# A change to a kernel

A Trainium2 kernel in Tile. Each change is traced through the code before it is run; then its result is given, and at the end why.

## The reference

~~~python
import numpy as np
import jax
import jax.numpy as jnp
def _softmax(x, axis=-1):
    return jax.nn.softmax(x, axis=axis)
def _gelu(x):
    return jax.nn.gelu(x, approximate=True)
def _silu(x):
    return jax.nn.silu(x)
def _sigmoid(x):
    return jax.nn.sigmoid(x)
def _layernorm(x, axis=-1, eps=1e-05):
    m = jnp.mean(x, axis=axis, keepdims=True)
    v = jnp.var(x, axis=axis, keepdims=True)
    return (x - m) / jnp.sqrt(v + eps)
def _scatter_add(tgt, idx, src, axis=0):
    return tgt.at[idx].add(src)
def _segment_sum(src, seg, n):
    return jax.ops.segment_sum(src, seg, n)
kernel_name = 'mk_adaln_d1_jaxref_r4_85f897'
def setup_inputs(seed: int=0):
    np.random.seed(seed)
    _w = jnp.asarray
    def _L0_attn_setup():
        import jax, jax.numpy as jnp
        import numpy as np
        import math
        B, T, D_IN, D_OUT = (2, 512, 1024, 1024)
        N_HEADS, N_KV = (32, 8)
        HEAD_DIM = D_OUT // N_HEADS
        GROUP_SIZE = N_HEADS // N_KV
        ROPE_BASE = 500000.0
        CTX = 512
        def _rope_tables(head_dim, base, seq_len):
            inv_freq = 1.0 / base ** (jnp.arange(0, head_dim, 2, dtype=jnp.float32) / head_dim)
            t = jnp.arange(seq_len, dtype=jnp.float32)
            freqs = jnp.einsum('i,j->ij', t, inv_freq)
            return (jnp.cos(freqs), jnp.sin(freqs))
        def _apply_rope(x, cos, sin):
            x1, x2 = jnp.split(x, 2, axis=-1)
            c = cos[None, None]
            s = sin[None, None]
            return jnp.concatenate([x1 * c - x2 * s, x1 * s + x2 * c], axis=-1)
        key = jax.random.key(seed)
        ks = jax.random.split(key, 5)
        scale = 0.02
        return {'x': jax.random.normal(ks[0], (B, T, D_IN), dtype=jnp.float32), 'Wq': jax.random.normal(ks[1], (D_IN, D_OUT), dtype=jnp.float32) * scale, 'Wk': jax.random.normal(ks[2], (D_IN, N_KV * HEAD_DIM), dtype=jnp.float32) * scale, 'Wv': jax.random.normal(ks[3], (D_IN, N_KV * HEAD_DIM), dtype=jnp.float32) * scale, 'Wo': jax.random.normal(ks[4], (D_OUT, D_OUT), dtype=jnp.float32) * scale}
    _L0_attn_in = _L0_attn_setup()
    def _L0_ffn_setup():
        import jax, jax.numpy as jnp
        import numpy as np
        R = 16
        LORA_ALPHA = 16
        SCALING = LORA_ALPHA / R
        key = jax.random.key(seed)
        kx, kr, ka = jax.random.split(key, 3)
        B, S, D, DO, E = (4, 512, 1024, 1024, 8)
        x = jax.random.normal(kx, (B, S, D), dtype=jnp.float32)
        bound_r = 1.0 / np.sqrt(D)
        route_w = jax.random.uniform(kr, (E, D), jnp.float32, -bound_r, bound_r)
        bound_a = 1.0 / np.sqrt(D)
        A = jax.random.uniform(ka, (E, R, D), jnp.float32, -bound_a, bound_a)
        kb = jax.random.fold_in(key, 7)
        Bw = jax.random.normal(kb, (E, DO, R), dtype=jnp.float32) * 0.02
        return {'x': x, 'route_w': route_w, 'A': A, 'Bw': Bw}
    _L0_ffn_in = _L0_ffn_setup()
    _L0_c = _w((lambda *s: np.random.randn(*s).astype(np.float32) * 0.05)(1, 1024))
    _L0_wmod = _w((lambda *s: np.random.randn(*s).astype(np.float32) * 0.05)(1024, 6 * 1024) * 1024 ** (-0.5))
    _d = {'L0_attn_x': _L0_attn_in['x'], 'L0_attn_Wq': _L0_attn_in['Wq'], 'L0_attn_Wk': _L0_attn_in['Wk'], 'L0_attn_Wv': _L0_attn_in['Wv'], 'L0_attn_Wo': _L0_attn_in['Wo'], 'L0_ffn_route_w': _L0_ffn_in['route_w'], 'L0_ffn_A': _L0_ffn_in['A'], 'L0_ffn_Bw': _L0_ffn_in['Bw'], 'L0_c': _L0_c, 'L0_wmod': _L0_wmod}
    _x0 = _d['L0_attn_x']
    _d['L0_attn_x'] = jax.random.normal(jax.random.fold_in(jax.random.key(seed), 1), (1, 2048, 1024), dtype=_x0.dtype)
    del _x0
    return _d
def reference(L0_attn_x, L0_attn_Wq, L0_attn_Wk, L0_attn_Wv, L0_attn_Wo, L0_ffn_route_w, L0_ffn_A, L0_ffn_Bw, L0_c, L0_wmod):
    def _L0_attn_ref(x, Wq, Wk, Wv, Wo):
        import jax, jax.numpy as jnp
        import numpy as np
        import math
        B, T, D_IN, D_OUT = (2, 512, 1024, 1024)
        N_HEADS, N_KV = (32, 8)
        HEAD_DIM = D_OUT // N_HEADS
        GROUP_SIZE = N_HEADS // N_KV
        ROPE_BASE = 500000.0
        CTX = 512
        def _rope_tables(head_dim, base, seq_len):
            inv_freq = 1.0 / base ** (jnp.arange(0, head_dim, 2, dtype=jnp.float32) / head_dim)
            t = jnp.arange(seq_len, dtype=jnp.float32)
            freqs = jnp.einsum('i,j->ij', t, inv_freq)
            return (jnp.cos(freqs), jnp.sin(freqs))
        def _apply_rope(x, cos, sin):
            x1, x2 = jnp.split(x, 2, axis=-1)
            c = cos[None, None]
            s = sin[None, None]
            return jnp.concatenate([x1 * c - x2 * s, x1 * s + x2 * c], axis=-1)
        b, t, _ = x.shape
        cos, sin = _rope_tables(HEAD_DIM, ROPE_BASE, t)
        q = (x @ Wq).reshape(b, t, N_HEADS, HEAD_DIM).transpose(0, 2, 1, 3)
        k = (x @ Wk).reshape(b, t, N_KV, HEAD_DIM).transpose(0, 2, 1, 3)
        v = (x @ Wv).reshape(b, t, N_KV, HEAD_DIM).transpose(0, 2, 1, 3)
        q = _apply_rope(q, cos, sin)
        k = _apply_rope(k, cos, sin)
        k_h = jnp.repeat(k, GROUP_SIZE, axis=1)
        v_h = jnp.repeat(v, GROUP_SIZE, axis=1)
        scores = jnp.einsum('bhqd,bhkd->bhqk', q, k_h) / math.sqrt(HEAD_DIM)
        causal = jnp.triu(jnp.ones((t, t), dtype=bool), k=1)
        scores = jnp.where(causal[None, None], jnp.finfo(scores.dtype).min, scores)
        attn = jax.nn.softmax(scores, axis=-1)
        ctx = jnp.einsum('bhqk,bhkd->bhqd', attn, v_h)
        ctx = ctx.transpose(0, 2, 1, 3).reshape(b, t, D_OUT)
        return ctx @ Wo
    def _L0_ffn_ref(x, route_w, A, Bw):
        import jax, jax.numpy as jnp
        import numpy as np
        R = 16
        LORA_ALPHA = 16
        SCALING = LORA_ALPHA / R
        logits = jnp.einsum('bsd,ed->bse', x, route_w)
        topk_v, topk_idx = jax.lax.top_k(logits, 1)
        E = logits.shape[-1]
        route_weight = jax.nn.one_hot(topk_idx[..., 0], E, dtype=logits.dtype) * topk_v
        h = jnp.einsum('bsd,erd->bser', x, A)
        wh = route_weight[..., None] * h
        out = jnp.einsum('bser,eor->bso', wh, Bw) * SCALING
        return out
    x = L0_attn_x
    mod = (_silu(L0_c) @ L0_wmod).reshape(L0_c.shape[0], 6, 1, -1)
    sa, ca, ga, sb, cb, gb = (mod[:, 0], mod[:, 1], mod[:, 2], mod[:, 3], mod[:, 4], mod[:, 5])
    ga = (2 * (ga >= 0) - 1) * jnp.maximum(jnp.abs(ga), 0.25)
    gb = (2 * (gb >= 0) - 1) * jnp.maximum(jnp.abs(gb), 0.25)
    h = _layernorm(x, axis=-1) * (1 + ca) + sa
    x = x + ga * _L0_attn_ref(h, L0_attn_Wq, L0_attn_Wk, L0_attn_Wv, L0_attn_Wo)
    h = _layernorm(x, axis=-1) * (1 + cb) + sb
    x = x + gb * _L0_ffn_ref(h, L0_ffn_route_w, L0_ffn_A, L0_ffn_Bw)
    return x
_drawn_inputs = setup_inputs
def setup_inputs(seed=0):
    import zlib
    import numpy as np
    out = dict(_drawn_inputs(seed))
    spreads = {}
    factors = {'L0_attn_Wq': 8.0,
     'L0_attn_Wk': 8.0,
     'L0_attn_Wv': 8.0,
     'L0_attn_Wo': 8.0,
     'L0_ffn_route_w': 4.193,
     'L0_ffn_A': 3.624,
     'L0_ffn_Bw': 3.392,
     'L0_c': 3.087,
     'L0_wmod': 3.207}
    for name, (base, spread) in spreads.items():
        noise = np.random.default_rng([zlib.crc32(name.encode()), seed]).standard_normal(out[name].shape)
        drawn = base * np.exp(spread * noise) if base else spread * noise
        out[name] = jnp.asarray(drawn.astype(out[name].dtype))
    for name, factor in factors.items():
        out[name] = (out[name] * factor).astype(out[name].dtype)
    return out
~~~

## The kernel

This version passes the check below. Parts that the changes do not touch are left out, as marked.

~~~python
import math
from contextlib import ExitStack
import concourse.bass as bass
import concourse.tile as tile
from concourse import mybir
# ... lines 6 to 11 stand in the diff
PSUM = bass.MemoryType.PSUM
P = 128
T = 2048
D = 1024
NC = D // P
HD = 32
NG = 8
E, R = 8, 16
ER = E * R
QB = 512
NQB = T // QB
TB = 256
NTB = T // TB
EPS = 1e-5
MASKED = -3.0e38
ROPE_BASE = 500000.0
@with_exitstack
def adaln_block_kernel(
    ctx: ExitStack,
    tc: tile.TileContext,
    x: bass.AP,
    wq: bass.AP,
    wk: bass.AP,
    wv: bass.AP,
    wo: bass.AP,
    ar: bass.AP,
    bw: bass.AP,
    c: bass.AP,
    wmod: bass.AP,
    cos: bass.AP,
    sin: bass.AP,
    rot: bass.AP,
    out: bass.AP,
):
    nc = tc.nc
    const = ctx.enter_context(tc.tile_pool(name="const", bufs=1))
    qpool = ctx.enter_context(tc.tile_pool(name="qpool", bufs=1))
# ... lines 49 to 61 stand in the diff
    c_sb = const.tile([P, NC], F32, name="c_sb")
    nc.sync.dma_start(c_sb, c)
# ... lines 64 to 69 stand in the diff
    gates = {}
    def load_wmod(pool, i, half):
        parts = []
        for kp in range(NC // 2):
            w = pool.tile([P, 2, 512], F32, tag="wmod", name=f"wmod_{i}_{half}_{kp}")
            col = i * D + half * 512
            nc.sync.dma_start(
                w,
                wmod[kp * 2 * P : (kp + 1) * 2 * P, col : col + 512].rearrange(
                    "(k p) n -> p k n", p=P
                ),
# ... lines 81 to 114 stand in the diff
        nc.vector.tensor_scalar_add(sgn, sgn, -1.0)
        nc.vector.tensor_mul(dst, ps, sgn)
        nc.vector.scalar_tensor_tensor(dst, dst, 0.25, sgn, ALU.max, ALU.mult)
    def normalize(pool, xt, xn, name):
        stats = pool.tile([P, 2, 6], F32, tag="stats", name=f"stats_{name}")
        for h in range(2):
            nc.vector.bn_stats(stats[:, h, :], xt[:, h * 512 : (h + 1) * 512])
        mv = pool.tile([P, 2], F32, tag="mv", name=f"mv_{name}")
        nc.vector.bn_aggr(mv, stats)
        var = pool.tile([P, 1], F32, tag="var", name=f"var_{name}")
        nc.vector.tensor_scalar_add(var, mv[:, 1:2], EPS)
        std = pool.tile([P, 1], F32, tag="std", name=f"std_{name}")
        nc.scalar.activation(std, var, AF.Sqrt)
        r0 = pool.tile([P, 1], F32, tag="r0", name=f"r0_{name}")
        nc.vector.reciprocal(r0, std)
        t = pool.tile([P, 1], F32, tag="nt", name=f"nt_{name}")
        nc.vector.scalar_tensor_tensor(t, var, r0, r0, ALU.mult, ALU.mult)
        nc.vector.tensor_scalar(t, t, -0.5, 1.5, ALU.mult, ALU.add)
        rstd = pool.tile([P, 1], F32, tag="rstd", name=f"rstd_{name}")
        nc.vector.tensor_mul(rstd, r0, t)
        nc.vector.tensor_scalar(xn, xt, mv[:, 0:1], rstd, ALU.subtract, ALU.mult)
    def modulate(dst, ps, scale, shift, k):
        if k % 2 == 0:
            nc.scalar.activation(
                dst, ps, AF.Identity, bias=shift[:, k : k + 1], scale=scale[:, k : k + 1]
            )
        else:
            nc.vector.tensor_scalar(
                dst, ps, scale[:, k : k + 1], shift[:, k : k + 1], ALU.mult, ALU.add
            )
    q_t = [
        qpool.tile([P, T], F32, tag=f"q{g}", name=f"q{g}") for g in range(NG)
# ... lines 147 to 154 stand in the diff
            rot_sb = wp.tile([P, P], F32, name="rot_sb")
            nc.scalar.dma_start(rot_sb, rot)
            wv_sb = wp.tile([P, NC, NG * HD], F32, name="wv_sb")
            nc.scalar.dma_start(wv_sb, wv.rearrange("(k p) n -> p k n", p=P))
            wk_sb = wp.tile([P, NC, NG * HD], F32, name="wk_sb")
            nc.scalar.dma_start(wk_sb, wk.rearrange("(k p) n -> p k n", p=P))
            wq_sb = []
            for k in range(NC):
                w = wp.tile([P, D], F32, tag=f"wq{k}", name=f"wq{k}")
                nc.scalar.dma_start(w, wq[k * P : (k + 1) * P, :])
                wq_sb.append(w)
            with tc.tile_pool(name="m_w", bufs=4) as mp, tc.tile_pool(
                name="m_ps", bufs=2, space=PSUM
            ) as mps:
                for i in (0, 1):
                    for half in range(2):
                        mod_column_half(mp, mps, "mod", i, half)
            with tc.tile_pool(name="a_h", bufs=2) as hp, tc.tile_pool(
                name="a_t", bufs=3
            ) as tp, tc.tile_pool(name="a_pt", bufs=2, space=PSUM) as ps_t, tc.tile_pool(
                name="a_pm", bufs=3, space=PSUM
            ) as ps_m, tc.tile_pool(name="a_pr", bufs=2, space=PSUM) as ps_r:
                def norm_block(b):
                    h_t = hp.tile([P, NC, TB], F32, tag="h_t", name=f"h_t_{b}")
                    for s in range(TB // P):
                        row = b * TB + s * P
                        xt = xp.tile([P, D], F32, tag="xt", name=f"xt_{b}_{s}")
                        nc.sync.dma_start(xt, x[row : row + P, :])
                        normalize(sp, xt, xt, f"a_{b}_{s}")
                        for kh in range(2):
                            ps = ps_t.tile([P, 4, P], F32, tag="pt", name=f"pt_{b}_{s}_{kh}")
                            for j in range(4):
                                k = kh * 4 + j
                                nc.tensor.transpose(
                                    ps[:, j, :], xt[:, k * P : (k + 1) * P], ident
                                )
                            for j in range(4):
                                k = kh * 4 + j
                                modulate(
                                    h_t[:, k, s * P : (s + 1) * P], ps[:, j, :],
                                    mod_cols[1], mod_cols[0], k,
                                )
                    cs = tp.tile([P, 2, TB], F32, tag="cs", name=f"cs_{b}", bufs=2)
                    nc.sync.dma_start(cs[:, 0, :], cos[:, b * TB : (b + 1) * TB])
                    nc.sync.dma_start(cs[:, 1, :], sin[:, b * TB : (b + 1) * TB])
                    return h_t, cs
                def project_block(b, h_t, cs):
                    cols = slice(b * TB, (b + 1) * TB)
                    for s in range(TB // P):
                        ps = ps_m.tile([P, NG * HD], F32, tag="pm", name=f"pv_{b}_{s}")
                        for k in range(NC):
                            nc.tensor.matmul(
                                ps, h_t[:, k, s * P : (s + 1) * P], wv_sb[:, k, :],
# ... lines 208 to 214 stand in the diff
                        pr = ps_r.tile([P, TB], F32, tag="pr", name=f"pr_{name}")
                        nc.tensor.matmul(pr, rot_sb, u, start=True, stop=True)
                        nc.vector.tensor_add(dst, pr, tcos)
                    pending = None
                    for m in range(2 + NG):
                        ps = ps_m.tile([P, TB], F32, tag="pm", name=f"pq_{b}_{m}")
                        for k in range(NC):
                            w = (
                                wk_sb[:, k, m * P : (m + 1) * P]
                                if m < 2
                                else wq_sb[k][:, (m - 2) * P : (m - 1) * P]
                            )
                            nc.tensor.matmul(
                                ps, w, h_t[:, k, :], start=(k == 0), stop=(k == NC - 1)
                            )
                        u = tp.tile([P, TB], F32, tag="u", name=f"u_{b}_{m}")
                        nc.vector.tensor_mul(u, ps, cs[:, 1, :])
                        tcos = tp.tile([P, TB], F32, tag="tcos", name=f"tcos_{b}_{m}")
                        nc.vector.tensor_mul(tcos, ps, cs[:, 0, :])
                        if pending is not None:
                            finish(*pending)
                        dst = k_t[m] if m < 2 else q_t[m - 2]
                        pending = (u, tcos, dst[:, cols], f"{b}_{m}")
                    finish(*pending)
                ready = norm_block(0)
                for b in range(NTB):
                    nxt = norm_block(b + 1) if b + 1 < NTB else None
                    project_block(b, *ready)
                    ready = nxt
        gpool = ctx.enter_context(tc.tile_pool(name="gpool", bufs=1, side="right"))
# ... lines 245 to 395 stand in the diff
        name="c_s", bufs=4
    ) as sp, tc.tile_pool(name="c_pb", bufs=4, space=PSUM) as ps_b, tc.tile_pool(
        name="c_pt", bufs=2, space=PSUM
    ) as ps_t, tc.tile_pool(name="c_pa", bufs=2, space=PSUM) as ps_a:
        ar_sb = wp.tile([P, NC, ER + E], F32, name="ar_sb")
        bw_sb = wp.tile([P, D], F32, name="bw_sb")
        wo_sb = []
        for k in range(NC):
            w = wp.tile([P, D], F32, tag=f"wo{k}", name=f"wo{k}")
            nc.sync.dma_start(w, wo[k * P : (k + 1) * P, :])
            nc.vector.tensor_mul(w, w, gates[2])
            wo_sb.append(w)
        nc.scalar.dma_start(ar_sb, ar.rearrange("(k p) n -> p k n", p=P))
        nc.scalar.dma_start(bw_sb, bw)
        nc.vector.tensor_mul(bw_sb, bw_sb, gates[5])
        def attn_out(t):
            xt = xp.tile([P, D], F32, tag="xt", name=f"cx_{t}")
            nc.sync.dma_start(xt, x[t * P : (t + 1) * P, :])
            for nh in range(2):
                cols = slice(nh * 512, (nh + 1) * 512)
                ps = ps_b.tile([P, 512], F32, tag="pb", name=f"pw_{t}_{nh}")
                for k in range(NC):
                    nc.tensor.matmul(
                        ps, q_t[k][:, t * P : (t + 1) * P], wo_sb[k][:, cols],
                        start=(k == 0), stop=(k == NC - 1),
                    )
                nc.vector.tensor_add(xt[:, cols], ps, xt[:, cols])
            xn = np_.tile([P, D], F32, tag="xn", name=f"xn_{t}")
            normalize(sp, xt, xn, f"c_{t}")
            return xt, xn
        def feature_major(t, xn):
            h_t = np_.tile([P, NC, P], F32, tag="h_t", name=f"ch_{t}")
            for kh in range(2):
                ps = ps_t.tile([P, 4, P], F32, tag="pt", name=f"cpt_{t}_{kh}")
                for j in range(4):
                    k = kh * 4 + j
                    nc.tensor.transpose(ps[:, j, :], xn[:, k * P : (k + 1) * P], ident)
                for j in range(4):
                    k = kh * 4 + j
                    modulate(h_t[:, k, :], ps[:, j, :], mod_cols[4], mod_cols[3], k)
            return h_t
        def route(t, h_t):
            ps = ps_a.tile([P, ER + E], F32, tag="pa", name=f"pa_{t}")
            for k in range(NC):
                nc.tensor.matmul(
                    ps, h_t[:, k, :], ar_sb[:, k, :], start=(k == 0), stop=(k == NC - 1)
                )
            logits = ps[:, ER : ER + E]
            top = sp.tile([P, 1], F32, tag="top", name=f"top_{t}")
            nc.vector.tensor_reduce(top, logits, AX.X, ALU.max)
            key = sp.tile([P, E], F32, tag="key", name=f"key_{t}")
            nc.vector.scalar_tensor_tensor(key, logits, top, ramp, ALU.is_equal, ALU.mult)
            first = sp.tile([P, 1], F32, tag="first", name=f"first_{t}")
            nc.vector.tensor_reduce(first, key, AX.X, ALU.max)
            weight = sp.tile([P, E], F32, tag="weight", name=f"weight_{t}")
            nc.vector.tensor_scalar(weight, key, first, top, ALU.is_equal, ALU.mult)
            wh = sp.tile([P, E, R], F32, tag="wh", name=f"wh_{t}")
            nc.vector.tensor_mul(
                wh,
                ps[:, :ER].rearrange("p (e r) -> p e r", r=R),
                weight.unsqueeze(2).to_broadcast([P, E, R]),
            )
            return wh
        def low_rank_out(t, xt, wh):
            pt = ps_t.tile([P, 4, P], F32, tag="pt", name=f"pwh_{t}")
            nc.tensor.transpose(pt[:, 0, :], wh.rearrange("p e r -> p (e r)"), ident)
            wh_t = sp.tile([P, P], F32, tag="wh_t", name=f"wh_t_{t}")
            nc.scalar.copy(wh_t, pt[:, 0, :])
            ot = np_.tile([P, D], F32, tag="ot", name=f"ot_{t}")
            for nh in range(2):
                cols = slice(nh * 512, (nh + 1) * 512)
                ps = ps_b.tile([P, 512], F32, tag="pb", name=f"pf_{t}_{nh}")
                nc.tensor.matmul(ps, wh_t, bw_sb[:, cols], start=True, stop=True)
                nc.vector.tensor_add(ot[:, cols], ps, xt[:, cols])
            nc.sync.dma_start(out[t * P : (t + 1) * P, :], ot)
        nt = T // P
        x1, h2, whs = {}, {}, {}
        for s in range(nt + 2):
            if s < nt:
                x1[s] = attn_out(s)
            if 1 <= s <= nt:
# ... lines 477 to 479 left out
            if 1 <= s <= nt:
                whs[s - 1] = route(s - 1, h2[s - 1])
def kernel(**inputs):
# ... lines 483 to 486 left out
    a = given["L0_ffn_A"].reshape(ER, D).T
    bw = given["L0_ffn_Bw"].transpose(0, 2, 1).reshape(ER, D)
    power = np.arange(0, HD, 2, dtype=np.float32) / np.float32(HD)
    inv_freq = np.float32(1.0) / np.power(np.float32(ROPE_BASE), power)
    angle = inv_freq[:, None] * np.arange(T, dtype=np.float32)[None, :]
    rows = np.arange(P) % (HD // 2)
    rot = np.zeros((P, P), np.float32)
    for m in range(P):
        if m % HD < HD // 2:
            rot[m + HD // 2, m] = -1.0
        else:
            rot[m - HD // 2, m] = 1.0
    named = {
        "x": given["L0_attn_x"].reshape(T, D),
# ... lines 501 to 504 left out
        "ar": np.concatenate([a, given["L0_ffn_route_w"].T], axis=1),
        "bw": bw,
        "c": given["L0_c"].reshape(NC, P).T,
        "wmod": given["L0_wmod"],
        "cos": np.cos(angle)[rows],
        "sin": np.sin(angle)[rows],
# ... lines 511 to 514 left out
    for name, v in named.items():
        v = np.ascontiguousarray(v)
        arrays[f"in_{name}_dram"] = v
        args.append(
            nc.dram_tensor(
# ... lines 520 to 522 left out
    args.append(nc.dram_tensor("out_0_dram", (T, D), F32, kind="ExternalOutput").ap())
# ... lines 524 to 526 left out
    return r.results[0]["out_0_dram"].reshape(1, T, D)
~~~

## The check

Each version is built for the chip and then run in the instruction-level simulator with its race detector on. The run must end, and the outputs must be finite and agree with the reference within bounds. A version can fail by a data race, a semaphore race, a deadlock, NaN or inf, wrong values, a read of memory that it has not written, or a refusal by the build. The simulator fills memory that was never written with NaN and refuses most reads of bytes that still belong to an earlier tile. Tile gives a tile its slot at its first write; tiles of one tag take their slots in the order in which the code first writes them, while other ready work may be reordered; a deadlock over slots is found when the kernel is built.

## Change 1, to the kernel above

~~~diff
--- before.py
+++ after.py
@@ -6,6 +6,7 @@
 from concourse.masks import make_identity
 from concourse._compat import with_exitstack
 F32 = mybir.dt.float32
+BF16 = mybir.dt.bfloat16
 AF = mybir.ActivationFunctionType
 ALU = mybir.AluOpType
 AX = mybir.AxisListType
@@ -49,13 +50,11 @@
     ident = const.tile([P, P], F32, name="ident")
     make_identity(nc, ident)
     causal = const.tile([P, 2, P], F32, name="causal")
-    causal_t = const.tile([P, 2, P], F32, name="causal_t")
-    for mask, step in ((causal, -1), (causal_t, 1)):
-        nc.gpsimd.memset(mask, 0.0)
-        nc.gpsimd.affine_select(
-            out=mask, in_=mask, pattern=[[0, 2], [step, P]], compare_op=ALU.is_ge,
-            fill=MASKED, base=0, channel_multiplier=-step,
-        )
+    nc.gpsimd.memset(causal, 0.0)
+    nc.gpsimd.affine_select(
+        out=causal, in_=causal, pattern=[[0, 2], [-1, P]], compare_op=ALU.is_ge,
+        fill=MASKED, base=0, channel_multiplier=1,
+    )
     ramp = const.tile([P, E], F32, name="ramp")
     for e in range(E):
         nc.gpsimd.memset(ramp[:, e : e + 1], float(E - e))
@@ -64,6 +63,11 @@
     silu_c = const.tile([P, NC], F32, name="silu_c")
     nc.scalar.activation(silu_c, c_sb, AF.Sigmoid)
     nc.vector.tensor_mul(silu_c, silu_c, c_sb)
+    silu_p = const.tile([P, NC, HD], F32, name="silu_p")
+    nc.gpsimd.memset(silu_p, 0.0)
+    nc.vector.tensor_copy(silu_p[:, :, 0], silu_c)
+    ones_p = const.tile([P, P], F32, name="ones_p")
+    nc.gpsimd.memset(ones_p, 1.0)
     mod_cols = {
         i: const.tile([P, NC], F32, tag=f"mod{i}", name=f"mod{i}") for i in (0, 1, 3, 4)
     }
@@ -81,34 +85,36 @@
             )
             parts.append(w)
         return parts
-    def mod_column_half(pool, pspool, tag, i, half):
+    def mod_rows(pool, pspool, tag, i, half):
         parts = load_wmod(pool, i, half)
         ps = pspool.tile([P, 512], F32, tag=tag, name=f"modps_{i}_{half}")
-        for k in range(NC):
-            nc.tensor.matmul(
-                ps[0:1, :], silu_c[:, k : k + 1], parts[k // 2][:, k % 2, :],
-                start=(k == 0), stop=(k == NC - 1),
-            )
-        row = pool.tile([1, 512], F32, tag="modrow", name=f"modrow_{i}_{half}", bufs=1)
-        nc.vector.tensor_copy(row, ps[0:1, :])
+        for r in range(2):
+            for q in range(4):
+                k = r * 4 + q
+                nc.tensor.matmul(
+                    ps[q * HD : (q + 1) * HD, :], silu_p[:, k, :], parts[k // 2][:, k % 2, :],
+                    start=(r == 0), stop=(r == 1),
+                )
+        rows = pool.tile([P, 512], F32, tag="modrow", name=f"modrow_{i}_{half}", bufs=1)
+        nc.vector.tensor_copy(rows, ps)
+        return rows
+    def mod_column_half(pool, pspool, tag, i, half):
+        rows = mod_rows(pool, pspool, tag, i, half)
         pst = pspool.tile([P, 512], F32, tag=tag, name=f"modpt_{i}_{half}")
         for j in range(4):
-            nc.tensor.transpose(
-                pst[:, j : j + 1], row[0:1, j * P : (j + 1) * P], ident[0:1, 0:1]
+            nc.tensor.matmul(
+                pst[:, j : j + 1], rows[:, j * P : (j + 1) * P], ones_p[:, 0:1],
+                start=True, stop=True,
             )
         dst = mod_cols[i][:, half * 4 : half * 4 + 4]
         if i in (1, 4):
             nc.vector.tensor_scalar_add(dst, pst[:, 0:4], 1.0)
         else:
             nc.vector.tensor_copy(dst, pst[:, 0:4])
-    def gate_half(pool, pspool, tag, i, half, silu_b):
-        parts = load_wmod(pool, i, half)
+    def gate_half(pool, pspool, tag, i, half):
+        rows = mod_rows(pool, pspool, tag, i, half)
         ps = pspool.tile([P, 512], F32, tag=tag, name=f"gateps_{i}_{half}")
-        for k in range(NC):
-            nc.tensor.matmul(
-                ps, silu_b[:, k, :], parts[k // 2][:, k % 2, :],
-                start=(k == 0), stop=(k == NC - 1),
-            )
+        nc.tensor.matmul(ps, ones_p, rows, start=True, stop=True)
         dst = gates[i][:, half * 512 : (half + 1) * 512]
         sgn = pool.tile([P, 512], F32, tag="gsgn", name=f"gsgn_{i}_{half}", bufs=1)
         nc.vector.tensor_scalar(sgn, ps, 0.0, 2.0, ALU.is_ge, ALU.mult)
@@ -147,8 +153,7 @@
     ]
     with tc.tile_pool(name="kv", bufs=1) as kvpool:
         k_t = [kvpool.tile([P, T], F32, tag=f"k{i}", name=f"k{i}") for i in range(2)]
-        v_sb = kvpool.tile([P, T // P, NG, 2 * HD], F32, name="v_sb")
-        nc.gpsimd.memset(v_sb[:, :, :, HD : 2 * HD], 1.0)
+        v_sb = kvpool.tile([P, T // P, NG, HD], F32, name="v_sb")
         with tc.tile_pool(name="wqkv", bufs=1) as wp, tc.tile_pool(
             name="a_x", bufs=3
         ) as xp, tc.tile_pool(name="a_s", bufs=4) as sp:
@@ -208,7 +213,7 @@
                                 start=(k == 0), stop=(k == NC - 1),
                             )
                         nc.scalar.copy(
-                            v_sb[:, b * (TB // P) + s, :, 0:HD],
+                            v_sb[:, b * (TB // P) + s, :, :],
                             ps.rearrange("p (g d) -> p g d", d=HD),
                         )
                     def finish(u, tcos, dst, name):
@@ -245,151 +250,188 @@
         for i in (2, 5):
             gates[i] = gpool.tile([P, D], F32, tag=f"gate{i}", name=f"gate{i}")
         with tc.tile_pool(name="b_k", bufs=2) as kp, tc.tile_pool(
-            name="b_e", bufs=3
-        ) as ep, tc.tile_pool(
-            name="b_s", bufs=2
-        ) as bp, tc.tile_pool(name="b_w", bufs=2) as mp, tc.tile_pool(
-            name="b_c", bufs=1
-        ) as bc, tc.tile_pool(name="b_ps", bufs=2, space=PSUM) as ps_s, tc.tile_pool(
-            name="b_po", bufs=2, space=PSUM
-        ) as ps_o, tc.tile_pool(name="b_pm", bufs=1, space=PSUM) as ps_x, tc.tile_pool(
-            name="b_pw", bufs=1, space=PSUM
-        ) as ps_w:
-            silu_b = bc.tile([P, NC, P], F32, name="silu_b")
-            nc.vector.tensor_copy(silu_b, silu_c.unsqueeze(2).to_broadcast([P, NC, P]))
-            qzs = []
-            for i in range(3):
-                qz = bc.tile([P, 4, QB], F32, tag=f"qz{i}", name=f"qz{i}")
-                nc.gpsimd.memset(qz, 0.0)
-                qzs.append(qz)
+            name="b_e", bufs=4
+        ) as ep, tc.tile_pool(name="b_s", bufs=2) as bp, tc.tile_pool(
+            name="b_w", bufs=4
+        ) as mp, tc.tile_pool(name="b_c", bufs=1) as bc, tc.tile_pool(
+            name="b_ps", bufs=3, space=PSUM
+        ) as ps_s, tc.tile_pool(name="b_po", bufs=1, space=PSUM) as ps_o:
+            ident_h = bc.tile([P, P], BF16, name="ident_h")
+            nc.vector.tensor_copy(ident_h, ident)
+            ones_h = bc.tile([P, P], BF16, name="ones_h")
+            nc.gpsimd.memset(ones_h, 1.0)
+            ones_k = bc.tile([P, HD], F32, name="ones_k")
+            nc.gpsimd.memset(ones_k, 1.0)
+            nbs = []
+            for i in range(2):
+                nb = bc.tile([P, 4, 4, HD], BF16, tag=f"nb{i}", name=f"nb{i}")
+                nc.gpsimd.memset(nb, 0.0)
+                nbs.append(nb)
             def keys(g):
-                ka = kp.tile([P, T], F32, tag="ka", name=f"ka_{g}")
+                kr = kp.tile([P, T], F32, tag="kr", name=f"kr_{g}")
                 r = (g % 4) * HD
-                nc.sync.dma_start(ka[0:HD, :], k_t[g // 4][r : r + HD, :])
-                for o in (32, 64, 96):
-                    nc.gpsimd.memset(ka[o : o + 32, :], 1.0)
-                return ka
-            def row_maxima(n, g, qb, ka):
-                qz = qzs[n % 3]
                 for j in range(4):
                     nc.sync.dma_start(
-                        qz[0:HD, j, :],
-                        q_t[g][j * HD : (j + 1) * HD, qb * QB : (qb + 1) * QB],
+                        kr[j * HD : (j + 1) * HD, :], k_t[g // 4][r : r + HD, :]
                     )
-                neg = bp.tile([P, 4, 4, HD], F32, tag="neg", name=f"neg_{g}_{qb}")
+                return kr
+            def score_tiles(name):
+                return [
+                    ps_s.tile([P, 2, QB], F32, tag="sc", name=f"{name}_{pr}")
+                    for pr in range(2)
+                ]
+            def maxima_units(n, g, qb, kr, state):
+                neg = bp.tile([P, 4, 4], F32, tag="neg", name=f"neg_{g}_{qb}")
+                state["neg"] = neg
+                units = []
                 for t in range(4):
-                    mx = bp.tile([P, 4, NQB], F32, tag="mx", name=f"mx_{g}_{qb}_{t}")
-                    for pr in range(2):
-                        for kc in range(qb + 1):
-                            nk = QB if kc < qb else (t + 1) * P
-                            ps = ps_s.tile(
-                                [P, 2, QB], F32, tag="sc", name=f"sm_{g}_{qb}_{t}_{pr}_{kc}"
+                    mx = bp.tile([P, 4, NQB], F32, tag="mx", name=f"mx_{g}_{qb}_{t}", bufs=3)
+                    def unit(t, kc, mx):
+                        nk = QB if kc < qb else (t + 1) * P
+                        ps = score_tiles(f"sm_{g}_{qb}_{t}_{kc}")
+                        q0 = qb * QB + t * P
+                        for j in range(4):
+                            rows = slice(j * HD, (j + 1) * HD)
+                            nc.tensor.matmul(
+                                ps[j // 2][:, j % 2, :nk],
+                                q_t[g][rows, q0 : q0 + P],
+                                kr[rows, kc * QB : kc * QB + nk],
+                                start=True, stop=True,
                             )
-                            for h in range(2):
-                                nc.tensor.matmul(
-                                    ps[:, h, :nk],
-                                    qz[0:96, 2 * pr + h, t * P : (t + 1) * P],
-                                    ka[0:96, kc * QB : kc * QB + nk],
-                                    start=True, stop=True,
-                                )
+                        for pr in range(2):
                             if kc == qb:
-                                diag = ps[:, :, t * P : (t + 1) * P]
+                                diag = ps[pr][:, :, t * P : (t + 1) * P]
                                 nc.vector.tensor_add(diag, diag, causal)
                             nc.vector.tensor_reduce(
-                                mx[:, 2 * pr : 2 * pr + 2, kc], ps[:, :, :nk], AX.X, ALU.max
+                                mx[:, 2 * pr : 2 * pr + 2, kc], ps[pr][:, :, :nk], AX.X, ALU.max
                             )
-                    m4 = bp.tile([P, 4], F32, tag="m4", name=f"m4_{g}_{qb}_{t}")
-                    nc.vector.tensor_reduce(
-                        m4, mx[:, :, : qb + 1], AX.X, ALU.max, negate=True
-                    )
-                    nc.vector.tensor_copy(
-                        neg[:, t], m4.unsqueeze(2).to_broadcast([P, 4, HD])
-                    )
-                return qz, neg
-            def shift_rows(g, qb, qz, neg):
-                ps = ps_x.tile([P, QB], F32, tag="px", name=f"px_{g}_{qb}")
+                        if kc == qb:
+                            nc.vector.tensor_reduce(
+                                neg[:, t], mx[:, :, : qb + 1], AX.X, ALU.max, negate=True
+                            )
+                    for kc in range(qb + 1):
+                        units.append(lambda t=t, kc=kc, mx=mx: unit(t, kc, mx))
+                return units
+            def shift_rows(n, g, qb, neg):
+                nb = nbs[n % 2]
+                rest = bp.tile([P, 4, 4], F32, tag="rest", name=f"rest_{g}_{qb}")
+                nc.vector.tensor_copy(nb[:, :, :, 0], neg)
+                nc.vector.tensor_sub(rest, neg, nb[:, :, :, 0])
+                nc.vector.tensor_copy(nb[:, :, :, 1], rest)
+                nc.vector.tensor_sub(rest, rest, nb[:, :, :, 1])
+                nc.vector.tensor_copy(nb[:, :, :, 2], rest)
+                px = ps_s.tile([P, 4, P], BF16, tag="sc", name=f"px_{g}_{qb}")
                 for t in range(4):
                     nc.tensor.transpose(
-                        ps[:, t * P : (t + 1) * P],
-                        neg[:, t].rearrange("p h r -> p (h r)"),
-                        ident,
+                        px[:, t, :], nb[:, t].rearrange("p h r -> p (h r)"), ident_h
                     )
-                for j in range(4):
-                    src = ps[j * HD : j * HD + 1, :]
-                    if j % 2 == 0:
-                        nc.vector.tensor_copy(qz[96:97, j, :], src)
-                    else:
-                        nc.scalar.copy(qz[96:97, j, :], src)
-            def attend(g, qb, ka, qz):
+                nt = bp.tile([P, QB], BF16, tag="nt", name=f"nt_{g}_{qb}")
+                nc.vector.tensor_copy(nt, px.rearrange("p t q -> p (t q)"))
+                return nt
+            def attend_units(g, qb, kr, nt):
                 nk = 4 * (qb + 1)
-                for pr in range(2):
-                    po = ps_o.tile([P, QB], F32, tag="po", name=f"po_{g}_{qb}_{pr}")
-                    def weighted_sum(kc, off, et):
-                        for h in range(2):
-                            nc.tensor.matmul(
-                                po[h * 64 : (h + 1) * 64, off:],
-                                v_sb[:, kc, g, :],
-                                et[:, h, off:],
-                                start=(kc == 0), stop=(kc == nk - 1),
-                            )
-                    pending = None
-                    for kc in range(nk):
-                        off = max(0, kc * P - qb * QB)
-                        ps = ps_s.tile(
-                            [P, 2, QB], F32, tag="sc", name=f"sc_{g}_{qb}_{pr}_{kc}"
-                        )
-                        for h in range(2):
-                            nc.tensor.matmul(
-                                ps[:, h, off:],
-                                ka[:, kc * P : (kc + 1) * P],
-                                qz[:, 2 * pr + h, off:],
-                                start=True, stop=True,
-                            )
-                        if kc >= 4 * qb:
-                            diag = ps[:, :, off : off + P]
-                            nc.vector.tensor_add(diag, diag, causal_t)
-                        et = ep.tile(
-                            [P, 2, QB], F32, tag="et", name=f"et_{g}_{qb}_{pr}_{kc}"
-                        )
+                po = ps_o.tile([P, QB], F32, tag="po", name=f"po_{g}_{qb}")
+                pd = ps_o.tile([P, QB], F32, tag="pd", name=f"pd_{g}_{qb}")
+                ets = {}
+                def offset(kc):
+                    return max(0, kc * P - qb * QB)
+                def weights(kc):
+                    off = offset(kc)
+                    ps = score_tiles(f"sc_{g}_{qb}_{kc}")
+                    q0 = qb * QB
+                    for j in range(4):
+                        rows = slice(j * HD, (j + 1) * HD)
+                        nc.tensor.matmul(
+                            ps[j // 2][:, j % 2, off:],
+                            kr[rows, kc * P : (kc + 1) * P],
+                            q_t[g][rows, q0 + off : q0 + QB],
+                            start=True, stop=False,
+                        )
+                    for j in range(4):
+                        rows = slice(j * HD, (j + 1) * HD)
+                        nc.tensor.matmul(
+                            ps[j // 2][:, j % 2, off:], ones_h[rows, :], nt[rows, off:],
+                            start=False, stop=True,
+                        )
+                    et = ep.tile([P, 4, QB], F32, tag="et", name=f"et_{g}_{qb}_{kc}")
+                    for pr in range(2):
                         nc.scalar.activation(
-                            et[:, :, off:], ps[:, :, off:], AF.Exp, scale=1.0 / math.sqrt(HD)
-                        )
-                        if pending is not None:
-                            weighted_sum(*pending)
-                        pending = (kc, off, et)
-                    weighted_sum(*pending)
-                    rd = bp.tile([P, QB], F32, tag="rd", name=f"rd_{g}_{qb}_{pr}")
-                    for h in range(2):
-                        o = h * 64
-                        nc.vector.reciprocal(rd[o : o + HD, :], po[o + HD : o + 2 * HD, :])
-                        row = (2 * pr + h) * HD
-                        nc.vector.tensor_mul(
-                            q_t[g][row : row + HD, qb * QB : (qb + 1) * QB],
-                            po[o : o + HD, :],
-                            rd[o : o + HD, :],
-                        )
+                            et[:, 2 * pr : 2 * pr + 2, off:], ps[pr][:, :, off:],
+                            AF.Exp, scale=1.0 / math.sqrt(HD),
+                        )
+                    if kc >= 4 * qb:
+                        diag = et[:, :, off : off + P]
+                        nc.gpsimd.affine_select(
+                            out=diag, in_=diag, pattern=[[0, 4], [1, P]], compare_op=ALU.is_ge,
+                            fill=0.0, base=0, channel_multiplier=-1,
+                        )
+                    ets[kc] = et
+                def weighted_sum(kc):
+                    off, et = offset(kc), ets[kc]
+                    for j in range(4):
+                        nc.tensor.matmul(
+                            po[j * HD : (j + 1) * HD, off:], v_sb[:, kc, g, :], et[:, j, off:],
+                            start=(kc == 0), stop=(kc == nk - 1),
+                        )
+                    if kc % 2 == 1:
+                        a = ets[kc - 1]
+                        nc.gpsimd.tensor_add(a[:, :, off:], a[:, :, off:], et[:, :, off:])
+                def total(kc):
+                    off, et = offset(kc), ets[kc]
+                    for j in range(4):
+                        nc.tensor.matmul(
+                            pd[j * HD : (j + 1) * HD, off:], ones_k, et[:, j, off:],
+                            start=(kc == 0), stop=(kc == nk - 2),
+                        )
+                def unit(kc):
+                    if kc < nk:
+                        weights(kc)
+                    if 1 <= kc <= nk:
+                        weighted_sum(kc - 1)
+                    if kc >= 3 and kc % 2 == 1:
+                        total(kc - 3)
+                def finish():
+                    unit(nk)
+                    unit(nk + 1)
+                    ctx_sb = bp.tile([P, QB], F32, tag="ctx", name=f"ctx_{g}_{qb}")
+                    nc.scalar.copy(ctx_sb, po)
+                    rd = bp.tile([P, QB], F32, tag="rd", name=f"rd_{g}_{qb}")
+                    nc.vector.reciprocal(rd, pd)
+                    nc.gpsimd.tensor_mul(
+                        q_t[g][:, qb * QB : (qb + 1) * QB], ctx_sb, rd
+                    )
+                return [lambda kc=kc: unit(kc) for kc in range(nk)], finish
             rest = [(i, half) for i in (2, 3, 4, 5) for half in range(2)]
             steps = [(g, qb) for g in range(NG) for qb in range(NQB)]
-            kas = {0: keys(0)}
-            cur = row_maxima(0, 0, 0, kas[0])
-            shift_rows(0, 0, *cur)
+            krs = {0: keys(0)}
+            state = {}
+            for u in maxima_units(0, 0, 0, krs[0], state):
+                u()
+            nt = shift_rows(0, 0, 0, state["neg"])
             for n, (g, qb) in enumerate(steps):
-                nxt = None
+                now, finish = attend_units(g, qb, krs[g], nt)
+                ahead = []
                 if n + 1 < len(steps):
                     g1, qb1 = steps[n + 1]
-                    if g1 not in kas:
-                        kas[g1] = keys(g1)
-                    nxt = row_maxima(n + 1, g1, qb1, kas[g1])
-                attend(g, qb, kas[g], cur[0])
-                if nxt is not None:
-                    shift_rows(*steps[n + 1], *nxt)
+                    ahead = maxima_units(n + 1, g1, qb1, krs[g1], state)
+                if qb == 1 and g + 1 < NG:
+                    krs[g + 1] = keys(g + 1)
+                done = 0
+                for k, u in enumerate(now):
+                    upto = len(ahead) * (k + 1) // len(now)
+                    for a in ahead[done:upto]:
+                        a()
+                    done = upto
+                    u()
+                if n + 1 < len(steps):
+                    nt = shift_rows(n + 1, g1, qb1, state["neg"])
+                finish()
                 if qb == 1:
                     i, half = rest[g]
                     if i in (3, 4):
-                        mod_column_half(mp, ps_w, "pw", i, half)
+                        mod_column_half(mp, ps_s, "sc", i, half)
                     else:
-                        gate_half(mp, ps_w, "pw", i, half, silu_b)
-                cur = nxt
+                        gate_half(mp, ps_s, "sc", i, half)
     with tc.tile_pool(name="c_w", bufs=1) as wp, tc.tile_pool(
         name="c_x", bufs=4
     ) as xp, tc.tile_pool(name="c_n", bufs=2) as np_, tc.tile_pool(
~~~

### Trace

**Step 1. Hunks.**
- Imports: adds `BF16`.
- Masks: drops `causal_t`; `causal` keeps step -1, multiplier 1.
- Constants: adds `silu_p` [128,8,32] and `ones_p`.
- Modulation: `mod_rows` packs four column tiles into one bank; `mod_column_half` and `gate_half` sum its rows with ones.
- `v_sb`: loses its ones half; the V copy index follows.
- Attention: new pools (`sc` 3 slots, `po` and `pd` 1 each, `et` 4), keys in four quadrants, row-tiled scores, a BF16 split of the shift, the mask moved after Exp, sums in `pd`.

**Step 2. Modulation.** Does any accumulation lose a term? `ps[q * HD : (q + 1) * HD, :]` takes k=0..3 with start, then k=4..7 without. Row 32q gets k=q plus k=q+4; the other 31 rows get zeros because `silu_p` is memset and only column 0 is filled. The Trainium skill's PSUM page puts a start's clearing at one bank by the quadrants written, so four open groups do not clear one another. `rows` is 128 deep and wholly written. Summing with `ones_p` over partitions gives the column form, and `nc.tensor.matmul(ps, ones_p, rows, ...)` gives it on every partition. Four parts fit four `wmod` slots in both pools. Closed.

**Step 3. Space.** PSUM: `sc` is [128,2,512] F32, 4 KiB, two banks, times 3 is six; `po` and `pd` make eight, which is exactly the capacity. The modulation tiles and the BF16 `px` borrow `sc` slots. SBUF: q 64, k 16, v 16, gates 8, kr 16, et 32, `b_w` about 20, `b_s` about 11, `b_c` about 3 KiB and small constants come to roughly 190 KiB, below 208.

**Step 4. Row tiles and banks.** Could two row tiles meet in one bank? For j=0..3 the output is `ps[j // 2][:, j % 2, ...]`: tile 0 banks 0 and 1, tile 1 banks 0 and 1. Each row tile has a bank of its own. The later `ones_h[rows, :]` matmul returns to the same j and bank, so it is the same row tile and PE order holds. It carries `start=False` over the same columns `off:`, whose bits the first matmul set. Operands start at 0, 32, 64 or 96 on both sides. Slot reuse waits for the readers of the older tile. No conflict.

**Step 5. Maxima and shift.** For qb=0, t=0, nk is 128; `diag` is columns 0..127 and gets `causal`, zero where query p ≥ key i. The maximum is thus over allowed keys only. For qb=1, t=3, kc=0 uses 512 keys and kc=1 uses 512 with the last 128 masked. `neg` is filled for all t at kc==qb. `nb` keeps three BF16 parts in columns 0..2 of each 32 and zeros elsewhere; the transpose puts head j at partitions 32j..32j+31, and `ones_h` adds the three parts to every key row. BF16 input gives BF16 `px`, in aligned runs of 128. The shift is right.

**Step 6. Slots of `et`, and sums.** With nk=4: unit 1 sums V for kc 0; unit 2 sums kc 1 and adds et1 into et0; unit 3 writes et3, sums kc 2, then runs `total(0)`. Unit 4 sums kc 3 and adds et3 into et2; unit 5 runs `total(2)` with stop. For nk=16, et0's last reader `total(0)` stands in unit 3, before et4's first write. Offsets of the odd tile are never below those of the even one, so every read byte is written. `po` and `pd` start at kc=0 with off=0, per quadrant. The next step's first writes come after `finish()`. No cycle.

**Step 7. Keys.** `krs[g + 1]` is built at qb==1, used by maxima at qb==3. Its slot held g-1, whose last matmuls stand in the step before (g,0). Closed.

**Step 8. Mask after Exp.** What does Exp see above the diagonal? The removed lines added `causal_t` to PSUM before `AF.Exp`. Now
`et[:, 2 * pr : 2 * pr + 2, off:], ps[pr][:, :, off:], AF.Exp`
runs on unmasked scores, and `affine_select` with `fill=0.0` follows. The shift is the maximum over allowed keys only, so a masked key is not bounded by zero.

Numbers: the normalized h has spread about 1, since the modulation is about 0.01. Wq and Wk have spread 0.02·8 = 0.16, so q and k have spread 0.16·32 ≈ 5.1, a score about √32·26 ≈ 148, and scaled by 1/√32 about 26. At qb=0, kc=0, query 0 has one allowed key, with score s00 of spread 26. Its block holds 127 masked keys, whose largest scaled score is near +65. The argument of Exp is that score minus s00, and fp32 exp overflows above 88.7. An s00 below about -24 suffices, roughly one head in five; there are 32 heads, and queries 1, 2, ... add chances. Overflow to +Inf in `et` is then practically certain, already in early steps.

**Step 9. Does the Inf reach an output?** `affine_select` covers keys kc*P.. against queries off..off+127, exactly the block with future keys, and selects rather than multiplies. `weighted_sum` and the gpsimd add come after it, ordered by dependence on `et`. The selected block therefore becomes finite; in later blocks a query already has 128 or more allowed keys, so overflow there is unlikely. The final outputs would stay finite and right, but the Exp instruction's own result holds Inf. The passing version avoided this: `MASKED = -3.0e38` is finite and preceded Exp.

**Step 10. Rest.** `ctx_sb` and `rd` are SBUF, so the gpsimd multiply touches no PSUM. The write to `q_t[g]` for qb follows every score matmul of that qb; the maxima ahead read other columns or another g. Closed.

**Step 11. Weighing.** No race, slot cycle, space overrun or wrong index was found. The single fault is the unmasked Exp, which overflows on these inputs on any schedule. Whether it counts depends on intermediate results being held to finiteness; the select would otherwise hide it. The forecast is Inf on the way, in `et` of the first query block.

Verdict before the run: it produces NaN or inf (chance of passing: 27 in 100).

### Result

The version produced NaN or inf.

~~~text
NonfiniteError: dt.float32@sc_0_0_0_0_2463_set:[[1024, 128], [1, 1024]]_acted has 1 nonfinite elements, 0.000762939453125%
~~~

## Trying a fix

Step 8 found this fault. `sc_0_0_0_0` is g=0, qb=0, kc=0, pr=0; one element of its 128 x 1024 is the printed 0.00076%. Future scores need an upper bound between the `ones_h` matmuls and `AF.Exp`; a clamp there keeps the later select.

~~~diff
--- before.py
+++ after.py
@@ -356,4 +356,9 @@
                     et = ep.tile([P, 4, QB], F32, tag="et", name=f"et_{g}_{qb}_{kc}")
                     for pr in range(2):
+                        if kc >= 4 * qb:
+                            future = ps[pr][:, :, off : off + P]
+                            nc.vector.tensor_scalar(
+                                future, future, 64.0, 64.0, ALU.min, ALU.min
+                            )
                         nc.scalar.activation(
                             et[:, 2 * pr : 2 * pr + 2, off:], ps[pr][:, :, off:],
~~~

All masked keys lie in the clamped 128 columns, so the scaled argument there is at most 64/√32, about 11.3, and Exp stays finite. Allowed shifted scores are at most rounding above zero and pass unchanged; the select still writes zeros. No tile is added. The vector write waits for the matmuls and precedes Exp on the same PSUM bytes. The remaining risk is `ALU.min`, a name no printed line uses, or a later fault hidden by the early stop. Chance of passing: 86 in 100.

The patched version passed the check.

The run passed, so with future scores capped at 64.0 before `AF.Exp` no fault remained that the check sees; the patched version was not run on a chip. The patch cures the overflow: Exp itself now stays finite. By the code the select still replaces every capped entry with zero, so if the select discards an Inf, no later value changes; what the patch mends is the intermediate that the check looks at. It gives up part of the change, since a vector instruction again stands between score matmuls and Exp on the diagonal blocks. Adding a mask there instead, as `causal_t` did, would make the select redundant.

## Why change 1 failed

The rule is that a shift bounds only the scores its maximum covered. Here `causal` is added before the reduction, so `neg` covers allowed keys, while Exp in `weights` also saw future ones. fp32 exp overflows above a scaled difference of about 88.7. This follows from the code and fp32 arithmetic. Before the change `nc.vector.tensor_add(diag, diag, causal_t)` protected these lines.

On a chip, likely only the checker objects: by the code, the fill replaces exactly the future-key entries before any matmul or add reads `et`. How `affine_select` treats an Inf there was not run.

The trace in hindsight. The forecast was right. Step 8 decided it, and its estimates hold on recount: 88.7 less 65 is about 24, 0.9 of a spread of 26, about one head in five. Step 9's "finite and right" outputs were not run for the failing version; the code supports them. Step 11's open doubt, whether an intermediate must be finite, is settled by the message: it must. The trace named no second fault, and the patched version showed none.

To carry over. When a mask moves from before Exp to after it, check that every score Exp sees is still bounded below the overflow, by the subtracted maximum, by a cap or by the range of the data; a later select to zero does not keep the intermediate finite.
